# Per-tile pipelining of the row-length and scaling stage of the third graph layer, across the Scalar and Vector engines

A Trainium2 kernel in raw Bass, reviewed for correctness before it was run.

## The reference

~~~python
import numpy as np
import jax
import jax.numpy as jnp
def _softmax(x, axis=-1):
    return jax.nn.softmax(x, axis=axis)
def _gelu(x):
    return jax.nn.gelu(x, approximate=True)
def _silu(x):
    return jax.nn.silu(x)
def _sigmoid(x):
    return jax.nn.sigmoid(x)
def _layernorm(x, axis=-1, eps=1e-05):
    m = jnp.mean(x, axis=axis, keepdims=True)
    v = jnp.var(x, axis=axis, keepdims=True)
    return (x - m) / jnp.sqrt(v + eps)
def _scatter_add(tgt, idx, src, axis=0):
    return tgt.at[idx].add(src)
def _segment_sum(src, seg, n):
    return jax.ops.segment_sum(src, seg, n)
kernel_name = 'mk_gnn_ffn_d2_gnn_r8_1ed52c'
def setup_inputs(seed: int=0):
    np.random.seed(seed)
    _w = jnp.asarray
    def _rec_inputs():
        import jax
        import jax.numpy as jnp
        _gk = jax.random.key(seed)
        x = -0.0003713 + 1 * jax.random.normal(jax.random.fold_in(_gk, 1), (6250, 256), jnp.float32)
        _s = jax.random.randint(jax.random.fold_in(_gk, 2), (50000,), 0, 6250, jnp.int32)
        _d = jax.random.randint(jax.random.fold_in(_gk, 3), (50000,), 0, 6250, jnp.int32)
        _loop = jnp.arange(6250, dtype=jnp.int32)
        src = jnp.concatenate([_s, _d, _loop])
        dst = jnp.concatenate([_d, _s, _loop])
        _o = jnp.argsort(dst, stable=True)
        src = src[_o]
        dst = dst[_o]
        edge_weight = jax.random.uniform(jax.random.fold_in(_gk, 12), (106250,), jnp.float32, 0.0, 0.999998)
        return (x, src, dst, edge_weight)
    x, src, dst, edge_weight = _rec_inputs()
    def _L0_gnn_setup():
        import jax, jax.numpy as jnp
        import numpy as np
        N_NODES = 6250
        N_EDGES = 37500
        D = 256
        EPS = 1e-12
        def _gcn_layer(x, W, b, src, dst, norm, n_nodes):
            xt = x @ W
            msg = xt[src] * norm[:, None]
            agg = jax.ops.segment_sum(msg, dst, num_segments=n_nodes)
            return jax.nn.relu(agg + b)
        key = jax.random.key(seed)
        ks = jax.random.split(key, 10)
        h5_all = jax.random.normal(ks[0], (N_NODES, D), dtype=jnp.float32)
        edge_index = jax.random.randint(ks[1], (2, N_EDGES), 0, N_NODES, dtype=jnp.int64)
        edge_weight = jax.random.uniform(ks[2], (N_EDGES,), dtype=jnp.float32)
        s = 1.0 / np.sqrt(D)
        W6 = jax.random.normal(ks[3], (D, D), dtype=jnp.float32) * s
        b6 = jnp.zeros((D,), dtype=jnp.float32)
        W7 = jax.random.normal(ks[4], (D, D), dtype=jnp.float32) * s
        b7 = jnp.zeros((D,), dtype=jnp.float32)
        Wp = jax.random.normal(ks[5], (D, D), dtype=jnp.float32) * s
        bp = jnp.zeros((D,), dtype=jnp.float32)
        return {'h5_all': h5_all, 'edge_index': edge_index, 'edge_weight': edge_weight, 'W6': W6, 'b6': b6, 'W7': W7, 'b7': b7, 'Wp': Wp, 'bp': bp}
    _L0_gnn_all = _L0_gnn_setup()
    _L0_gnn_in = {k: v for k, v in _L0_gnn_all.items() if k in ('W6', 'b6', 'W7', 'b7', 'Wp', 'bp')}
    del _L0_gnn_all
    def _L0_ffn_setup():
        import math
        import jax, jax.numpy as jnp
        import numpy as np
        CAPACITY_FACTOR = 1.25
        TOP_K = 2
        LN_EPS = 1e-05
        def _layer_norm(x, gamma, beta):
            mu = jnp.mean(x, axis=-1, keepdims=True)
            var = jnp.var(x, axis=-1, keepdims=True)
            return (x - mu) * jax.lax.rsqrt(var + LN_EPS) * gamma + beta
        key = jax.random.key(seed)
        ks = jax.random.split(key, 4)
        B, S, D, F, E = (8, 512, 256, 512, 8)
        x = jax.random.normal(ks[0], (B, S, D), dtype=jnp.float32)
        Wr = jax.random.normal(ks[1], (D, E), dtype=jnp.float32) / np.sqrt(D)
        br = jnp.zeros((E,), jnp.float32)
        W1 = jax.random.normal(ks[2], (E, D, F), dtype=jnp.float32) / np.sqrt(D)
        b1 = jnp.zeros((E, F), jnp.float32)
        W2 = jax.random.normal(ks[3], (E, F, D), dtype=jnp.float32) / np.sqrt(F)
        b2 = jnp.zeros((E, D), jnp.float32)
        gamma = jnp.ones((D,), jnp.float32)
        beta = jnp.zeros((D,), jnp.float32)
        return {'x': x, 'Wr': Wr, 'br': br, 'W1': W1, 'b1': b1, 'W2': W2, 'b2': b2, 'gamma': gamma, 'beta': beta}
    _L0_ffn_all = _L0_ffn_setup()
    _L0_ffn_in = {k: v for k, v in _L0_ffn_all.items() if k in ('Wr', 'br', 'W1', 'b1', 'W2', 'b2', 'gamma', 'beta')}
    del _L0_ffn_all
    def _L1_gnn_setup():
        import jax, jax.numpy as jnp
        import numpy as np
        N = 1250
        E = 37500
        D = 256
        key = jax.random.key(seed)
        k1, k2, k3, k4 = jax.random.split(key, 4)
        x = jax.random.normal(k1, (N, D), dtype=jnp.float32)
        edge_index = jax.random.randint(k2, (2, E), 0, N, dtype=jnp.int32)
        s = 1.0 / np.sqrt(D)
        W1 = jax.random.uniform(k3, (D, D), jnp.float32, -s, s)
        b1 = jnp.zeros((D,), jnp.float32)
        W2 = jax.random.uniform(k4, (D, D), jnp.float32, -s, s)
        b2 = jnp.zeros((D,), jnp.float32)
        return {'x': x, 'W1': W1, 'b1': b1, 'W2': W2, 'b2': b2, 'edge_index': edge_index}
    _L1_gnn_all = _L1_gnn_setup()
    _L1_gnn_in = {k: v for k, v in _L1_gnn_all.items() if k in ('W1', 'b1', 'W2', 'b2')}
    del _L1_gnn_all
    def _L1_ffn_setup():
        import math
        import jax, jax.numpy as jnp
        import numpy as np
        CAPACITY_FACTOR = 1.25
        key = jax.random.key(seed)
        ks = jax.random.split(key, 5)
        B, L, D, F, E = (8, 1024, 256, 1024, 8)
        h = jax.random.normal(ks[0], (B, L, D), dtype=jnp.float32)
        gate_w = jax.random.normal(ks[1], (D, E), dtype=jnp.float32) * 0.02
        gate_b = jnp.zeros((E,), dtype=jnp.float32)
        w1 = jax.random.normal(ks[2], (E, D, F), dtype=jnp.float32) * (1.0 / math.sqrt(D))
        b1 = jnp.zeros((E, F), dtype=jnp.float32)
        w2 = jax.random.normal(ks[3], (E, F, D), dtype=jnp.float32) * (1.0 / math.sqrt(F))
        b2 = jnp.zeros((E, D), dtype=jnp.float32)
        return {'h': h, 'gate_w': gate_w, 'gate_b': gate_b, 'w1': w1, 'b1': b1, 'w2': w2, 'b2': b2}
    _L1_ffn_all = _L1_ffn_setup()
    _L1_ffn_in = {k: v for k, v in _L1_ffn_all.items() if k in ('gate_w', 'gate_b', 'w1', 'b1', 'w2', 'b2')}
    del _L1_ffn_all
    return {'x': x, 'src': src, 'dst': dst, 'edge_weight': edge_weight, 'L0_gnn_W6': _L0_gnn_in['W6'], 'L0_gnn_b6': _L0_gnn_in['b6'], 'L0_gnn_W7': _L0_gnn_in['W7'], 'L0_gnn_b7': _L0_gnn_in['b7'], 'L0_gnn_Wp': _L0_gnn_in['Wp'], 'L0_gnn_bp': _L0_gnn_in['bp'], 'L0_ffn_Wr': _L0_ffn_in['Wr'], 'L0_ffn_br': _L0_ffn_in['br'], 'L0_ffn_W1': _L0_ffn_in['W1'], 'L0_ffn_b1': _L0_ffn_in['b1'], 'L0_ffn_W2': _L0_ffn_in['W2'], 'L0_ffn_b2': _L0_ffn_in['b2'], 'L0_ffn_gamma': _L0_ffn_in['gamma'], 'L0_ffn_beta': _L0_ffn_in['beta'], 'L1_gnn_W1': _L1_gnn_in['W1'], 'L1_gnn_b1': _L1_gnn_in['b1'], 'L1_gnn_W2': _L1_gnn_in['W2'], 'L1_gnn_b2': _L1_gnn_in['b2'], 'L1_ffn_gate_w': _L1_ffn_in['gate_w'], 'L1_ffn_gate_b': _L1_ffn_in['gate_b'], 'L1_ffn_w1': _L1_ffn_in['w1'], 'L1_ffn_b1': _L1_ffn_in['b1'], 'L1_ffn_w2': _L1_ffn_in['w2'], 'L1_ffn_b2': _L1_ffn_in['b2']}
def reference(x, src, dst, edge_weight, L0_gnn_W6, L0_gnn_b6, L0_gnn_W7, L0_gnn_b7, L0_gnn_Wp, L0_gnn_bp, L0_ffn_Wr, L0_ffn_br, L0_ffn_W1, L0_ffn_b1, L0_ffn_W2, L0_ffn_b2, L0_ffn_gamma, L0_ffn_beta, L1_gnn_W1, L1_gnn_b1, L1_gnn_W2, L1_gnn_b2, L1_ffn_gate_w, L1_ffn_gate_b, L1_ffn_w1, L1_ffn_b1, L1_ffn_w2, L1_ffn_b2):
    import jax
    import jax.numpy as jnp
    def _L0_gnn_ref(h5_all, edge_index, edge_weight, W6, b6, W7, b7, Wp, bp):
        import jax, jax.numpy as jnp
        import numpy as np
        N_NODES = 6250
        N_EDGES = 37500
        D = 256
        EPS = 1e-12
        def _gcn_layer(x, W, b, src, dst, norm, n_nodes):
            xt = x @ W
            msg = xt[src] * norm[:, None]
            agg = jax.ops.segment_sum(msg, dst, num_segments=n_nodes)
            return jax.nn.relu(agg + b)
        src, dst = (edge_index[0], edge_index[1])
        deg_out = jax.ops.segment_sum(edge_weight, src, num_segments=N_NODES)
        deg_in = jax.ops.segment_sum(edge_weight, dst, num_segments=N_NODES)
        norm = edge_weight * jax.lax.rsqrt(deg_out[src] * deg_in[dst] + EPS)
        h6 = _gcn_layer(h5_all, W6, b6, src, dst, norm, N_NODES)
        h7 = _gcn_layer(h6, W7, b7, src, dst, norm, N_NODES)
        out = h7 @ Wp + bp
        return out
    def _L0_ffn_ref(x, Wr, br, W1, b1, W2, b2, gamma, beta):
        import math
        import jax, jax.numpy as jnp
        import numpy as np
        CAPACITY_FACTOR = 1.25
        TOP_K = 2
        LN_EPS = 1e-05
        def _layer_norm(x, gamma, beta):
            mu = jnp.mean(x, axis=-1, keepdims=True)
            var = jnp.var(x, axis=-1, keepdims=True)
            return (x - mu) * jax.lax.rsqrt(var + LN_EPS) * gamma + beta
        B, S, D = x.shape
        E = Wr.shape[1]
        N = B * S
        K = TOP_K
        logits = jnp.mean(x, axis=1) @ Wr + br
        routing_weights = jax.nn.softmax(logits, axis=-1)
        capacity = float(math.ceil(N * CAPACITY_FACTOR / E))
        expected_loads = routing_weights.sum(axis=0) * (N / B)
        scale = jnp.where(expected_loads > capacity, capacity / expected_loads, 1.0)
        routing_weights = jax.nn.softmax(routing_weights * scale, axis=-1)
        rw_tok = jnp.broadcast_to(routing_weights[:, None, :], (B, S, E)).reshape(N, E)
        top_w, top_i = jax.lax.top_k(rw_tok, K)
        top_w = jax.nn.softmax(top_w, axis=-1)
        xf = x.reshape(N, D)
        h = jax.nn.gelu(jnp.einsum('nd,edf->enf', xf, W1) + b1[:, None, :], approximate=False)
        y = jnp.einsum('enf,efd->end', h, W2) + b2[:, None, :]
        w_dense = jnp.zeros((N, E), x.dtype).at[jnp.arange(N)[:, None], top_i].add(top_w)
        out = jnp.einsum('ne,end->nd', w_dense, y).reshape(B, S, D)
        out = _layer_norm(out + x, gamma, beta)
        return out
    def _L1_gnn_ref(x, W1, b1, W2, b2, edge_index):
        import jax, jax.numpy as jnp
        import numpy as np
        N = 1250
        E = 37500
        D = 256
        n = x.shape[0]
        loops = jnp.arange(n, dtype=edge_index.dtype)
        src = jnp.concatenate([edge_index[0], loops])
        dst = jnp.concatenate([edge_index[1], loops])
        deg = jax.ops.segment_sum(jnp.ones(src.shape[0], x.dtype), dst, num_segments=n)
        dinv = jnp.where(deg > 0, jax.lax.rsqrt(jnp.maximum(deg, 1e-12)), 0.0)
        norm = dinv[src] * dinv[dst]
        def gcn_conv(h, W, b):
            m = (h @ W)[src] * norm[:, None]
            return jax.ops.segment_sum(m, dst, num_segments=n) + b
        x1 = gcn_conv(x, W1, b1)
        x1 = x1 / jnp.maximum(jnp.linalg.norm(x1, axis=-1, keepdims=True), 1e-12)
        x2 = gcn_conv(x1, W2, b2)
        return x2 + x
    def _L1_ffn_ref(h, gate_w, gate_b, w1, b1, w2, b2):
        import math
        import jax, jax.numpy as jnp
        import numpy as np
        CAPACITY_FACTOR = 1.25
        B, L, D = h.shape
        E = gate_w.shape[1]
        T = B * L
        C = max(1, math.ceil(CAPACITY_FACTOR * T / E))
        x = h.reshape(T, D)
        logits = x @ gate_w + gate_b
        probs = jax.nn.softmax(logits, axis=-1)
        idx = jnp.argmax(probs, axis=-1)
        prb = jnp.take_along_axis(probs, idx[:, None], axis=1)[:, 0]
        one_hot = jax.nn.one_hot(idx, E, dtype=jnp.float32)
        pos = (jnp.cumsum(one_hot, axis=0) * one_hot).sum(-1).astype(jnp.int32) - 1
        kept = pos < C
        pos_safe = jnp.where(kept, pos, C)
        buf = jnp.zeros((E, C, D), dtype=h.dtype).at[idx, pos_safe].set(x, mode='drop')
        hmid = jax.nn.relu(jnp.einsum('ecd,edf->ecf', buf, w1) + b1[:, None, :])
        ybuf = jnp.einsum('ecf,efd->ecd', hmid, w2) + b2[:, None, :]
        pos_g = jnp.minimum(pos, C - 1)
        y_tok = ybuf[idx, pos_g] * (prb * kept)[:, None]
        y = y_tok.reshape(B, L, D)
        y = jnp.nan_to_num(y, nan=0.0, posinf=10000.0, neginf=-10000.0)
        return y
    edge_index = jnp.stack([src, dst])
    x = x + _L0_gnn_ref(_layernorm(x, axis=-1), edge_index, edge_weight, L0_gnn_W6, L0_gnn_b6, L0_gnn_W7, L0_gnn_b7, L0_gnn_Wp, L0_gnn_bp)
    x = x + _L0_ffn_ref(_layernorm(x, axis=-1)[None], L0_ffn_Wr, L0_ffn_br, L0_ffn_W1, L0_ffn_b1, L0_ffn_W2, L0_ffn_b2, L0_ffn_gamma, L0_ffn_beta)[0]
    x = x + _L1_gnn_ref(_layernorm(x, axis=-1), L1_gnn_W1, L1_gnn_b1, L1_gnn_W2, L1_gnn_b2, edge_index)
    x = x + _L1_ffn_ref(_layernorm(x, axis=-1)[None], L1_ffn_gate_w, L1_ffn_gate_b, L1_ffn_w1, L1_ffn_b1, L1_ffn_w2, L1_ffn_b2)[0]
    return x
_drawn_inputs = setup_inputs
def setup_inputs(seed=0):
    import zlib
    import numpy as np
    out = dict(_drawn_inputs(seed))
    spreads = {'L0_gnn_b6': (0.0, 0.1),
     'L0_gnn_b7': (0.0, 0.1),
     'L0_gnn_bp': (0.0, 0.1),
     'L0_ffn_br': (0.0, 0.1),
     'L0_ffn_b1': (0.0, 0.349),
     'L0_ffn_b2': (0.0, 0.1),
     'L0_ffn_gamma': (1.0, 0.2),
     'L0_ffn_beta': (0.0, 0.1),
     'L1_gnn_b1': (0.0, 0.8),
     'L1_gnn_b2': (0.0, 0.1),
     'L1_ffn_gate_b': (0.0, 0.33),
     'L1_ffn_b1': (0.0, 0.8),
     'L1_ffn_b2': (0.0, 0.8)}
    factors = {'L1_gnn_W1': 7.181, 'L1_gnn_W2': 6.131}
    for name, (base, spread) in spreads.items():
        noise = np.random.default_rng([zlib.crc32(name.encode()), seed]).standard_normal(out[name].shape)
        drawn = base * np.exp(spread * noise) if base else spread * noise
        out[name] = jnp.asarray(drawn.astype(out[name].dtype))
    for name, factor in factors.items():
        out[name] = (out[name] * factor).astype(out[name].dtype)
    return out
~~~

## The kernel before

This version passed the check below.

Parts that the change does not touch are left out, as marked.

~~~python
import concourse.bass as bass
from concourse import mybir
from contextlib import ExitStack
N = 6250
D = 256
NE = 106250
P = 128
NT = -(-N // P)
NP = NT * P
LAST = N - (NT - 1) * P
U = 7
RL = 4 * U
GROUPS = ((0, 2), (2, 4), (4, 5), (5, 6), (6, 7))
NI = NT // U
KC = D // P
ROW1 = D + 4
Q = 4
RS_ = 8
PX = (NT - 1) * D // (Q * ROW1)
ROUND = RS_ + PX
PXT = -(-PX * Q * ROW1 // D)
NB = -(-NE // (P * P))
NC = -(-(-(-NE // P)) // 16) * 16
NGR = NC // Q
AHEAD = 4
BEHIND = 5
W = 64
LOW = 64
HIGH = NP // LOW
NPW = NP + W
HB = 8
NBT = NC // HB
PB = 3
FIRST, LAP = 6, 12
assert FIRST + LAP * NI + 4 + U <= NBT
NG = -(-NE // (P * P)) * P // Q
BK = 4
EC = NB * P
# ... lines 39 to 41 left out
CAP = -(-(5 * N) // (4 * E1))
RB = -(-CAP // P)
LASTR = CAP - (RB - 1) * P
HALF = (CAP + 1) // 2
DUMP = E1 * CAP
CLEAR = -(-DUMP // (16 * P))
GT = U * P
DG = D + E1
EPS_LN = 1e-5
EPS_DEG = 1e-12
# ... lines 52 to 69 left out
def gnn_ffn(nc, x, src, dst, edge_weight, W6, b6, W7, b7, Wp, bp, Wr, br, W1a, b1a, W2a, b2a, gamma, beta,
            G1, g1, G2, g2, gate_w, gate_b, w1, b1, w2, b2, out):
    f32, i32, u32, i16, bf16 = (mybir.dt.float32, mybir.dt.int32, mybir.dt.uint32, mybir.dt.int16, mybir.dt.bfloat16)
    ALU, ACT, AX, ENG = mybir.AluOpType, mybir.ActivationFunctionType, mybir.AxisListType, mybir.EngineType
# ... lines 74 to 77 left out
    tab1 = nc.dram_tensor("tab1", [NP, ROW1], f32).ap()
    tab2 = nc.dram_tensor("tab2", [NP, D], f32).ap()
    tab3 = nc.dram_tensor("tab3", [NP, D], f32).ap()
    tab4 = nc.dram_tensor("tab4", [NP, D], f32).ap()
    slots_x = nc.dram_tensor("slots_x", [DUMP + NP, ROW1], f32).ap()
    before_y = nc.dram_tensor("before_y", [NP, D], f32).ap()
    meta_d = nc.dram_tensor("meta_d", [2, EC], f32).ap()
    degrees_d = nc.dram_tensor("degrees_d", [2, NP], f32).ap()
    tab1_v = tab1.rearrange("(h l) d -> l h d", l=LOW)
    ctx = ExitStack()
    with ctx:
        def sb(name, shape, dt=f32):
            return ctx.enter_context(nc.sbuf_tensor(name, shape, dt))
        def sem(name):
            return ctx.enter_context(nc.semaphore(name))
        X = sb("X", [P, NT * D])
        ACC = sb("ACC", [P, (NT + 1) * D])
        WORK = sb("WORK", [P, 14912])
        SRC = sb("SRC", [P, EC], i32)
        DST = sb("DST", [P, EC])
        EW = sb("EW", [P, EC])
        NRM = sb("NRM", [P, EC])
        XIN = sb("XIN", [P, U * D])
        XT = sb("XT", [P, U * D])
        WA = sb("WA", [P, KC * D])
        WBC = sb("WBC", [P, 2 * KC * D])
        BA = sb("BA", [P, D])
        BB = sb("BB", [P, D])
        BC = sb("BC", [P, D])
        GAM = sb("GAM", [P, D])
        BET = sb("BET", [P, D])
        IDN = sb("IDN", [P, P])
        ONE = sb("ONE", [P, P])
        TRI = sb("TRI", [P, P])
        BASE = sb("BASE", [1, NG], i32)
        EXTRA = sb("EXTRA", [1, NG + 1], i32)
        EWX = sb("EWX", [P, 2 * Q])
        SPOT = sb("SPOT", [1, 2 * NG], i32)
        IDX = sb("IDX", [P, Q], i32)
        IOTA = sb("IOTA", [P, P], i16)
        VALID = sb("VALID", [P, NT])
        MV = sb("MV", [P, NT * 2])
        RS = sb("RS", [P, NT])
        SD = sb("SD", [P, NT])
        DINV = sb("DINV", [P, NT])
# ... lines 123 to 126 left out
        SSQ = sb("SSQ", [P, NT])
        NRV = sb("NRV", [P, NT])
        IDS = sb("IDS", [P, NT], i32)
        IDB = sb("IDB", [P, 2 * RB], i32)
        DIE = sb("DIE", [P, 4 * Q])
        DIX = sb("DIX", [P, Q])
        DRX = sb("DRX", [P, Q])
        PRD = sb("PRD", [P, 4 * Q])
        DRT = sb("DRT", [P, 4 * Q])
        DRI = sb("DRI", [P, 4 * Q])
        B7C = sb("B7C", [P, KC])
        RSD = sb("RSD", [P, NT])
        OPR = sb("OPR", [P, NT])
        NMR = sb("NMR", [P, NT])
        EPSL = sb("EPSL", [P, 1])
        EPSD = sb("EPSD", [P, 1])
        ZERO = sb("ZERO", [P, 1])
        SM = sb("SM", [1, 128])
        EXI = sb("EXI", [1, 4], i32)
        WAB = sb("WAB", [P, 2])
        MNT = sb("MNT", [P, KC])
        WRS = sb("WRS", [P, KC * E0])
        GWS = sb("GWS", [P, KC * E1])
        CNT = sb("CNT", [P, NT])
        FILL = sb("FILL", [P, ROW1])
        GBS = sb("GBS", [P, E1])
        GSUM = sb("GSUM", [P, E1])
        B1S = sb("B1S", [P, 2 * FC0])
        B1L = sb("B1L", [P, E1 * FC1])
        PSA = ctx.enter_context(nc.psum_tensor("PSA", [P, 8 * 512], f32))
        PS = [PSA[:, b * 512:(b + 1) * 512] for b in range(8)]
# ... lines 158 to 165 left out
        E_SRC, E_DST = carve(EC).bitcast(i32), carve(EC).bitcast(i32)
        E_W, E_SF, E_DF, T_I = carve(EC), carve(EC), carve(EC), carve(EC).bitcast(i32)
        TEMP = carve(2 * NB)
        S_HI, S_LO = carve(EC), carve(EC)
        LO, HI, LOWW = (carve(2 * HB * width) for width in (LOW, HIGH, LOW))
        STATS = carve(6 * NT)
        assert at[0] <= (NT + 1) * D
        SETS, SET = NGR // RS_, RS_ * Q * W
        SDG = ACC[:, 0:3 * SET]
        ROWS = [WORK[:, j * ROW1:(j + 1) * ROW1] for j in range(RS_ * Q)]
        DEGO = WORK[:, 0:RS_ * Q * ROW1].rearrange("p (j w) -> p j w", w=ROW1)
        ROWS_X = [X[:, j * ROW1:(j + 1) * ROW1] for j in range(PX * Q)]
        DEGO_X = X[:, 0:PX * Q * ROW1].rearrange("p (j w) -> p j w", w=ROW1)
        DIB = WORK[:, RS_ * Q * ROW1:RS_ * Q * ROW1 + NPW]
        DIB_END = DIB[:, NP:NPW]
        DEGROW = DIB[0:2, :]
        assert RS_ * Q * ROW1 + NPW <= 14912
        WB, WC = WBC[:, 0:KC * D], WBC[:, KC * D:2 * KC * D]
        WG = WBC[:, 0:KC * DG]
        REL = WBC[:, 0:EC]
        DOX = NRM[0:LOW, 0:HIGH * 4]
        SEL = [v[:, k * Q * P:(k + 1) * Q * P] for v, n in ((XIN, 3), (XT, 2)) for k in range(n)]
        SELX = XT[:, 2 * Q * P:3 * Q * P]
        DEGS = XT[:, 3 * Q * P:3 * Q * P + Q * W]
        SELD, PLACES = PS[6][:, 0:Q * W], PS[7][:, 0:P]
        NS = len(SEL)
        assert NS > AHEAD
        META = WORK[:, 3 * U * D:3 * U * D + 2 * EC]
        EWO = XT
        GMIN, GMAX = XIN[:, 0:NG], XIN[:, NG:2 * NG]
        EXF = XIN[0:1, 2 * NG:3 * NG + 1]
        SPT = XIN[0:1, 2 * EC - NG:2 * EC].bitcast(i32)
        INT, PART = XIN[:, 0:EC].bitcast(i32), XT[:, 0:EC]
        TT = WORK[:, 0:2 * U * D]
        TU = WORK[:, 2 * U * D:3 * U * D]
        H7T = [WORK[:, 5376 + k * KC * GT:5376 + (k + 1) * KC * GT] for k in range(2)]
        HID = [XIN, XT]
        RUN, RSM = [XIN[:, k * D:(k + 1) * D] for k in range(2)], XIN[:, 2 * D:2 * D + NT]
        RSL, NEG = XIN[:, 3 * D:3 * D + 1], XIN[:, 3 * D + 1:3 * D + 2]
        SFT = [WORK[:, 8960 + k * KC * GT:8960 + (k + 1) * KC * GT] for k in range(2)]
        FT = [WORK[:, 8960 + k * D:8960 + (k + 1) * D] for k in range(BK)]
        XG = [WORK[:, RS_ * Q * ROW1 + k * D:RS_ * Q * ROW1 + (k + 1) * D] for k in range(2)]
# ... lines 208 to 214 left out
        YS = WORK[:, 9780:9780 + 2 * RB * D]
        W1L = ACC[:, 0:2 * KC * F1]
        W2L = ACC[:, 4096:4096 + 2 * FC1 * D]
        RBF = ACC[:, 8192:8192 + 2 * RB * ROW1]
        B2L = [GAM, BET]
        YV, YC, YE = ([XT[:, (3 * k + n) * D:(3 * k + n + 1) * D] for k in range(2)] for n in range(3))
        YM = XT[:, 6 * D:7 * D].bitcast(i32)
        WGT = MV[:, 0:2 * RB]
        NX = NT * E1
        G0 = 8960 + BK * D
        LG, TA, PA, E8, E8I = (WORK[:, G0 + k * NX:G0 + (k + 1) * NX] for k in range(5))
        MX, SE, PRB, IXF, POS, KEP, SLT, DMP, NIDI, NID, DMN = (
            WORK[:, G0 + 5 * NX + k * 64:G0 + 5 * NX + k * 64 + NT] for k in range(11))
        NY = E1 * (NT + len(GROUPS))
        GY = G0 + 5 * NX + 11 * 64
        OH, CU, CUM = (WORK[:, GY + k * NY:GY + (k + 1) * NY] for k in range(3))
        RESET = [WORK[:, GY + 3 * NY + k * 128:GY + 3 * NY + (k + 1) * 128] for k in range(2)]
        assert GY + 3 * NY + 256 <= 14912
        RING = [WORK[:, u * ROW1:(u + 1) * ROW1] for u in range(RL)]
        RINGS = WORK[:, 0:RL * ROW1].rearrange("p (u d) -> p u d", d=ROW1)
# ... lines 235 to 277 left out
        s_v7, s_d7 = sem("variances_of_7"), sem("deviations_of_7")
        s_w2, s_sq, s_nr = sem("second_weights_loaded"), sem("squares_ready"), sem("lengths_ready")
        s_gate, s_pos = sem("rows_times_gate"), sem("positions_read")
        s_n6 = sem("last_scales")
# ... lines 282 to 295 left out
        block = ctx.enter_context(nc.Block())
        TAB1, TAB2, TAB3, TAB4 = range(4)
        NU = 2 * FC0 * 2
        NU1 = FC1 * 2
        PARTS = ((0, RB - 1, P), (RB - 1, RB, LASTR))
        def in_x(layer, g):
            return layer == 0 and g < 2 * ROUND and g % ROUND >= RS_
        def turn_of(layer, g):
            n = NGR * layer + g
# ... lines 305 to 326 left out
        def stage(t):
            s = t % (2 * U)
            return TT[:, s * D:(s + 1) * D]
        def sums(t):
            return ACC[:, t * D:(t + 1) * D]
        def turned(n):
# ... lines 333 to 359 left out
        def _(sp):
# ... lines 361 to 377 left out
            def store_table(k, tab):
                for i in range(NI):
                    b = i % 2
                    for u in range(U):
                        t = U * i + u
                        sp.wait_ge(s_put, NT * k + t + 1)
                        sp.dma_start(tab[t * P:(t + 1) * P, 0:D], sums(t) if k >= TAB3 else stage(t)).then_inc(s_st[b], 16)
                    if i:
                        sp.wait_ge(s_st[1 - b], 16 * U * ((4, 3)[1 - b] * k + (i - 1) // 2 + 1))
# ... lines 387 to 448 left out
            store_table(TAB3, tab3)
            store_table(TAB4, tab4)
            def load_expert(e):
                k = e % 2
# ... lines 453 to 481 left out
        def _(po):
# ... lines 483 to 495 left out
            def gather_edges(layer, tab, width):
                for g in range(NGR):
                    m = turn_of(layer, g)
                    if layer == 0 and g == ROUND:
                        po.wait_ge(s_din, 1)
                        po.memset(SDG, 0.0).then_inc(s_sz, 1)
# ... lines 502 to 561 left out
            gather_wide(tab3, D)
            table_stored(TAB4)
            po.iota(NIDI.bitcast(i32), pattern=[[P, NT]], base=0, channel_multiplier=1).then_inc(s_nid, 1)
            po.iota(E8I.bitcast(i32), pattern=[[0, NT], [1, E1]], base=0, channel_multiplier=0).then_inc(s_nid, 1)
# ... lines 566 to 599 left out
        def _(pe):
# ... lines 601 to 610 left out
            for b in range(NBT):
# ... lines 612 to 614 left out
                for j in range(HB):
                    k = b % 2 * HB + j
                    last = pe.matmul(hsrc, LOWW[:, k * LOW:(k + 1) * LOW], HI[:, k * HIGH:(k + 1) * HIGH],
                                     start=(b == 0 and j == 0), stop=(b == NBT - 1 and j == HB - 1))
                last.then_inc(s_hp, 1)
            def degree_sums(into, weights, chosen):
# ... lines 621 to 625 left out
            for g in range(NGR):
                k, n = divmod(g, RS_)
                if not n and k >= 4:
                    pe.wait_ge(s_da, RS_ * (k - 3))
                if not n % 2:
                    pe.wait_ge(s_sd, g // 2 + 1)
                last = degree_sums(PS[1 + k % 4][0:2, n * W:(n + 1) * W], EWO[:, 2 * Q * g:2 * Q * (g + 1)],
# ... lines 633 to 674 left out
            def gate_step(g):
                n, turn = divmod(g, 3)
                if turn == 1 and n < NT + KC:
                    turn_node(n)
                if turn == 2 and 2 <= n < NT + KC + 3:
                    gate_node(n - 2)
            def sum_edges(layer):
# ... lines 682 to 704 left out
            def turn_sums(t, n):
                if t >= turned(n):
                    pe.wait_ge(s_ft, NT * n + t - turned(n) + 1)
                for c in range(KC):
                    last = pe.transpose(slot_f(t, n)[:, c * P:(c + 1) * P], sums(t)[:, c * P:(c + 1) * P], IDN[:, :])
                last.then_inc(s_tt, 1)
            def tile_products(w, used, taken, n):
# ... lines 712 to 772 left out
            def turn_rows(i):
                for u in range(U):
# ... lines 775 to 778 left out
                    for c in range(KC):
                        last = pe.transpose(slot_t(t)[:, c * P:(c + 1) * P],
                                            HID[i % 2][:, u * D + c * P:u * D + (c + 1) * P], IDN[:, :])
                    last.then_inc(s_xtp, 1)
            def up_products(i):
# ... lines 784 to 808 left out
            for i in range(NI):
                if i:
                    turn_rows(i)
                up_products(i)
                if not i:
                    pe.wait_ge(s_fws, 1)
                down_products(i)
            pe.wait_ge(s_od, NT)
            sum_edges(2)
            pe.wait_ge(s_w2, 64)
            tile_products(WA, s_u5, s_a5, 2)
            pe.wait_ge(s_a5, NT)
            sum_edges(3)
            def positions(j):
# ... lines 823 to 884 left out
        def _(ac):
# ... lines 886 to 891 left out
            def deviation_of_batch(i, n):
                ac.wait_ge(s_vb, NI * n + i + 1)
                ac.activation(SD[:, U * i:U * (i + 1)].rearrange("p (t a) -> p t a", a=1),
                              MV[:, 2 * U * i:2 * U * (i + 1)].rearrange("p (t c) -> p t c", c=2)[:, :, 1:2],
                              ACT.Sqrt, bias=EPSL[:, :]).then_inc(s_sb, 1)
            def normalise_first(t):
                if t >= 2 * U and t % U == 0:
                    ac.wait_ge(s_stg, t - U)
                ac.activation(stage(t), X[:, t * D:(t + 1) * D], ACT.Identity, bias=NMR[:, t:t + 1],
                              scale=RS[:, t:t + 1]).then_inc(s_put, 1)
            for b in range(NBT):
                ac.wait_ge(s_hs, b + 1)
                if b >= 2:
                    ac.wait_ge(s_hp, b - 1)
                for j in range(HB - PB):
                    k, c = b % 2 * HB + j, HB * b + j
                    last = ac.activation(LOWW[:, k * LOW:(k + 1) * LOW], LO[:, k * LOW:(k + 1) * LOW], ACT.Copy,
                                         scale=EW[:, c:c + 1])
                last.then_inc(s_hw, 1)
                i, step = divmod(b - FIRST - LAP, LAP)
                if step == 0 and 0 <= i < NI:
                    deviation_of_batch(i, 0)
                i, step = divmod(b - FIRST - LAP - 4, LAP)
                if 0 <= i < NI and step < U:
                    if not step:
                        ac.wait_ge(s_nmx, i + 1)
                    normalise_first(U * i + step)
            ac.wait_ge(s_metad, 32)
            ac.wait_ge(s_hp, NBT)
            ac.activation(ACC[:, 3 * SET:(NT + 1) * D], ZERO[:, :].to_broadcast([P, (NT + 1) * D - 3 * SET]), ACT.Copy)\
                .then_inc(s_sz, 1)
            def roots(g):
                h = slice(Q * (g % 4), Q * (g % 4 + 1))
                ac.wait_ge(s_prd, g + 1)
                ac.activation(DRT[:, h], PRD[:, h], ACT.Sqrt, bias=EPSD[:, :]).then_inc(s_dr, 1)
            def scale_selection(g):
                ac.wait_ge(s_nm, g + 1)
                for j in range(Q):
                    part = SEL[g % NS][:, j * P:(j + 1) * P]
                    last = ac.activation(part, part, ACT.Copy, scale=NRM[:, Q * g + j:Q * g + j + 1])
                last.then_inc(s_scl, 1)
            def copy_turned(into, t, n):
                ac.wait_ge(s_tt, NT * n + t + 1)
                ac.activation(into, by_block(slot_f(t, n)), ACT.Copy).then_inc(s_ft, 1)
            for g in range(3):
                roots(g)
# ... lines 938 to 946 left out
            with ac.If(window_count(ENG.Activation, NG) > 0):
                with ac.Fori(0, NGR) as g:
                    with ac.If(window_count(ENG.Activation, g) > 0):
                        ac.wait_ge(s_rp, ac.snap(turn))
                        ac.activation(DRT[:, 0:Q], PRD[:, 0:Q], ACT.Sqrt, bias=EPSD[:, :]).then_inc(s_rs, 1)
                        ac.reg_add(turn, turn, 1)
                    ac.nop()
                ac.nop()
            ac.wait_ge(s_cnt, 1)
            ac.activation(DINV[:, :], CNT[:, :], ACT.Sqrt).then_inc(s_root, 1)
            for m in range(NT + BK - 1):
                if m < NT:
# ... lines 959 to 966 left out
                if i >= 2:
                    ac.wait_ge(s_stg, NT * TAB2 + U * (i - 1))
                ac.activation(stage(t), TU[:, t % U * D:(t % U + 1) * D], ACT.Relu).then_inc(s_put, 1)
            ac.wait_ge(s_par, 144)
            def copy_batch(i):
# ... lines 972 to 977 left out
            for n in range(4 * NI):
# ... lines 979 to 982 left out
                ac.activation(H7T[i % 2][:, fo * GT + hf * (GT // 2):fo * GT + (hf + 1) * (GT // 2)],
                              PS[n % 3][:, 0:GT // 2], ACT.Relu, bias=B7C[:, fo:fo + 1]).then_inc(s_h7, 1)
                if n % 4 == 3 and i >= 2:
                    deviation_of_batch(i - 2, 1)
                if n % 4 == 3 and 1 <= i < NI - 1:
                    copy_batch(i + 1)
            for i in range(NI - 2, NI):
# ... lines 990 to 992 left out
            ac.wait_ge(s_e1, 2)
            ac.activation(SM[0:1, 48:56], SM[0:1, 40:48], ACT.Exp, bias=SM[0:1, 3:4]).then_inc(s_x1, 1)
            ac.wait_ge(s_e1, 3)
            ac.activation(SM[0:1, 113:114], SM[0:1, 112:113], ACT.Exp).then_inc(s_x1, 1)
            def copy_rows(i):
                for u in range(U):
                    t = U * i + u
                    ac.wait_ge(s_xtp, t + 1)
                    ac.activation(by_block(XT0)[:, :, u * P:(u + 1) * P], by_block(slot_t(t)), ACT.Copy)\
                        .then_inc(s_xt, 1)
            def gelus(i):
                for q in range(NU):
                    fe, hf = q // 2, q % 2
                    ac.wait_ge(s_up, NU * i + q + 1)
                    ac.activation(H0[:, fe * GT + hf * (GT // 2):fe * GT + (hf + 1) * (GT // 2)],
                                  PS[q % 4][:, 0:GT // 2], ACT.Gelu, bias=B1S[:, fe:fe + 1]).then_inc(s_hid, 1)
            def deviation_of_tiles(n, u0, u1):
                ac.wait_ge(s_v7, n)
                ac.activation(NR7[:, u0:u1].rearrange("p (u a) -> p u a", a=1),
                              MV7[:, 2 * u0:2 * u1].rearrange("p (u c) -> p u c", c=2)[:, :, 1:2],
                              ACT.Sqrt, bias=EPSL[:, :]).then_inc(s_d7, 1)
            copy_rows(0)
            ac.wait_ge(s_fw, 64)
            gelus(0)
            for i in range(1, NI):
                copy_rows(i)
                deviation_of_tiles(i, 0, U)
                gelus(i)
                deviation_of_batch(i - 1, 2)
            deviation_of_tiles(NI, 0, BK)
            deviation_of_tiles(NI + 1, BK, U)
            deviation_of_batch(NI - 1, 2)
            for t in range(NT):
                ac.wait_ge(s_xn, t + 1)
                x_t = X[:, t * D:(t + 1) * D]
                ac.activation(x_t, x_t, ACT.Identity, bias=NMR[:, t:t + 1]).then_inc(s_xb, 1)
            def lengths(i):
                for u in range(U):
                    t = U * i + u
                    ac.wait_ge(s_a5, t + 1)
                    last = ac.activation(TU[:, u * D:(u + 1) * D], HID[i % 2][:, u * D:(u + 1) * D], ACT.Square,
                                         accum_out=SSQ[:, t:t + 1])
                last.then_inc(s_sq, 1)
                ac.wait_ge(s_sq, i + 1)
                ac.activation(NRV[:, U * i:U * (i + 1)], SSQ[:, U * i:U * (i + 1)], ACT.Sqrt).then_inc(s_nr, 1)
            def stage_scaled(i):
                ac.wait_ge(s_nrv, i + 1)
                for u in range(U):
                    t = U * i + u
                    ac.activation(sums(t), HID[i % 2][:, u * D:(u + 1) * D], ACT.Copy, scale=NRV[:, t:t + 1])\
                        .then_inc(s_put, 1)
            lengths(0)
            for i in range(NI):
                if i + 1 < NI:
                    lengths(i + 1)
                stage_scaled(i)
            def copy_last(t):
                if t >= BK:
                    ac.wait_ge(s_u6, t - BK + 1)
                copy_turned(by_block(FT[t % BK]), t, 3)
            def normalise(i):
                deviation_of_batch(i, 3)
                ac.wait_ge(s_n6, i + 1)
                if U * i >= RL:
                    ac.wait_ge(s_sct[U * i % RL // U], 16 * U * (U * i // RL))
                for u in range(U):
                    t = U * i + u
                    ac.activation(RING[t % RL][:, 0:D], X[:, t * D:(t + 1) * D], ACT.Identity, bias=NMR[:, t:t + 1],
                                  scale=RS[:, t:t + 1]).then_inc(s_nrm, 1)
            def exponents(j):
                a, b = U * GROUPS[j][0] * E1, U * GROUPS[j][1] * E1
                ac.wait_ge(s_ei, j + 1)
                ac.activation(TA[:, a:b], TA[:, a:b], ACT.Exp).then_inc(s_eo, 1)
            for n in range(NT + KC):
                ac.wait_ge(s_lt, n + 1)
                if n >= 2:
                    ac.wait_ge(s_gate, n - 1)
                ac.activation(XG[n % 2], slot_n(n), ACT.Copy).then_inc(s_lc, 1)
            ac.wait_ge(s_gate, NT + KC + 1)
            ac.activation(LG, PS[6][:, 0:NX], ACT.Copy).then_inc(s_lc, 1)
            for c in range(KC):
                ac.activation(WG[:, c * DG + D:(c + 1) * DG], slot_g(NT + c), ACT.Copy).then_inc(s_lc, 1)
            ac.activation(GSUM[:, :], slot_g(NT + KC), ACT.Copy).then_inc(s_lc, 1)
            for t in range(BK - 1):
                copy_last(t)
            for t in range(NT):
                if t + BK - 1 < NT:
                    copy_last(t + BK - 1)
                for j, (i0, i1) in enumerate(GROUPS):
                    if t == U * i1 + 2:
                        exponents(j)
                if t % U == U - 1:
                    normalise(t // U)
            exponents(len(GROUPS) - 1)
            for e in range(E1):
                for r in range(RB):
                    ac.wait_ge(s_1t, RB * e + r + 1)
                    if e and r == 0:
                        ac.wait_ge(s_1u, NU1 * e)
                    rows = min(P, CAP - r * P)
                    ac.activation(by_block(XT1)[:, :, r * P:r * P + rows],
                                  by_block(PS[r % BK][:, 0:D])[:, :, 0:rows], ACT.Copy)\
                        .then_inc(s_1x, 1)
                if e:
# ... lines 1097 to 1106 left out
        def _(ve):
# ... lines 1108 to 1179 left out
            for b in range(NBT):
# ... lines 1181 to 1192 left out
                if b in statistics:
                    statistics_of(statistics[b])
                i, turn = divmod(b - FIRST - LAP - 2, LAP)
                if turn == 0 and 0 <= i < NI:
                    scales_of_batch(i)
            ve.wait_ge(s_hp, NBT)
# ... lines 1199 to 1288 left out
            def wide_groups(layer):
                with ve.If(window_count(ENG.DVE, NG) > 0):
                    with ve.Fori(0, NGR) as g:
                        extra = window_count(ENG.DVE, g)
                        with ve.If(extra > 0):
                            base = a_node(first_node(g))
                            chained(ve.tensor_copy(IDX[:, :], edges(SRC, g)))
                            ve.sem_inc(s_ri, 1)
                            if not layer:
                                wide_norms(g, base, extra)
                            chained(ve.tensor_copy(DRX[:, :], edges(DST, g)))
# ... lines 1300 to 1351 left out
            def sum_weighted():
# ... lines 1353 to 1370 left out
                for g in range(NGR):
# ... lines 1372 to 1384 left out
                    if n < NGR:
                        step(degrees_of(DEGS, SELD, window_of(n)))
                        step(place(SEL[n % NS], edges(DST, n)))
                    if not g:
                        ve.wait_ge(s_sz, 2)
                    ve.wait_ge(s_p, g + 1)
# ... lines 1391 to 1421 left out
            def degree_selection(b):
                return ve.tensor_tensor(
                    SDG[:, b % 12 * HB * W:(b % 12 + 1) * HB * W].rearrange("p (j n) -> p j n", n=W),
                    PLACES[:, 0:W].rearrange("p (a n) -> p a n", a=1).to_broadcast([P, HB, W]),
                    by_edge(REL[:, HB * b:HB * (b + 1)]).to_broadcast([P, HB, W]), ALU.is_equal)
            def add_degrees(sums, first):
                nodes = DEGROW[:, bass.ds(first, W)]
                return ve.tensor_tensor(nodes, nodes, sums, ALU.add)
            def wide_degrees():
                with ve.If(window_count(ENG.DVE, NG) > 0):
# ... lines 1432 to 1449 left out
            for g in range(NGR):
                k, n = divmod(g, RS_)
                load_window(g)
                if not n:
                    ve.wait_ge(s_dp, g + RS_)
                if g:
                    ve.wait_ge(s_da, g)
                add_degrees(PS[1 + k % 4][0:2, n * W:(n + 1) * W], window_of(g)).then_inc(s_da, 1)
                if n % 2 and g // 2 + RS_ < NGR // 2:
                    degree_selection(g // 2 + RS_).then_inc(s_sd, 1)
            ve.wait_ge(s_da, NGR)
# ... lines 1461 to 1489 left out
            for t in range(NT):
                ve.wait_ge(s_u2, t + 1)
                if t >= U:
                    ve.wait_ge(s_put, NT * TAB2 + t - U + 1)
                ve.tensor_tensor(TU[:, t % U * D:(t % U + 1) * D], slot_p(t), BA[:, :], ALU.add).then_inc(s_a2, 1)
            def add_bias(t):
                if t < NT:
# ... lines 1497 to 1509 left out
            def add_to_mean(t):
                scale = RSL if t == NT - 1 else RS[:, t:t + 1]
                if t >= 2:
                    ve.wait_ge(s_dv, summed[t - 2])
                run = RUN[t % 2]
                step(ve.scalar_tensor_tensor(run, X[:, t * D:(t + 1) * D], scale, run, ALU.mult, ALU.add))
                summed.append(dve.now())
            def row_stats(t):
# ... lines 1518 to 1524 left out
            for t in range(NT):
                i, u = divmod(t, U)
                ve.wait_ge(s_d3, t + 1)
                x_t = X[:, t * D:(t + 1) * D]
# ... lines 1529 to 1534 left out
                if u == U - 1:
# ... lines 1536 to 1539 left out
                    row_moments(t).then_inc(s_vb, 1)
                if i and not u:
                    scales_of_rows(i - 1)
                if i:
# ... lines 1544 to 1597 left out
            def feed(i):
                for u in range(U):
                    t = U * i + u
                    ve.tensor_scalar(slot(HID[i % 2], u), X[:, t * D:(t + 1) * D], MV[:, 2 * t:2 * t + 1],
                                     RS[:, t:t + 1], ALU.subtract, ALU.mult).then_inc(s_xin, 1)
            feed(0)
# ... lines 1604 to 1622 left out
            def add_biases(i):
                ve.wait_ge(s_xtp, U * (i + 1))
                y, x7 = (v.rearrange("p (u d) -> p u d", d=D) for v in (HID[i % 2][:, :], X[:, U * i * D:U * (i + 1) * D]))
                for v, other in ((y, BC), (x7, BET)):
                    step(ve.tensor_tensor(v, v, other[:, :].rearrange("p (a d) -> p a d", a=1)
                                          .to_broadcast([P, U, D]), ALU.add))
                settle()
            def take(i, u0, u1):
                for u in range(u0, u1):
                    t = U * i + u
                    y = slot(HID[i % 2], u)
                    ve.wait_ge(s_mm, t + 1)
                    ve.tensor_tensor(y, slot_o(t), y, ALU.add).then_inc(s_od, 1)
# ... lines 1636 to 1640 left out
            def finish(i, n, u0, u1):
                ve.wait_ge(s_d7, n)
                step(ve.reciprocal(R7[:, u0:u1], NR7[:, u0:u1]))
                for u in range(u0, u1):
                    y = slot(HID[i % 2], u)
                    last = ve.scalar_tensor_tensor(y, y, MV7[:, 2 * u:2 * u + 1], GAM[:, :], ALU.subtract, ALU.mult)
                step(last)
                settle()
                for u in range(u0, u1):
                    x_t = X[:, (U * i + u) * D:(U * i + u + 1) * D]
                    last = ve.scalar_tensor_tensor(x_t, slot(HID[i % 2], u), R7[:, u:u + 1], x_t, ALU.mult, ALU.add)
                step(last)
                settle()
# ... lines 1654 to 1662 left out
            def stage_third(i):
# ... lines 1664 to 1668 left out
                settle()
                for t in range(U * i, U * (i + 1)):
                    ve.tensor_scalar(sums(t), X[:, t * D:(t + 1) * D], MV[:, 2 * t:2 * t + 1], RSD[:, t:t + 1],
                                     ALU.subtract, ALU.mult).then_inc(s_put, 1)
            add_biases(0)
            for i in range(NI - 1):
                feed(i + 1)
                if i:
                    stage_third(i - 1)
                take(i, 0, U)
                finish(i, i + 1, 0, U).then_inc(s_vb, 1)
                add_biases(i + 1)
            stage_third(NI - 2)
            take(NI - 1, 0, BK)
            step(finish(NI - 1, NI, 0, BK))
            take(NI - 1, BK, U)
            finish(NI - 1, NI + 1, BK, U).then_inc(s_vb, 1)
            stage_third(NI - 1)
            ve.wait_ge(s_w2, 64)
            step(ve.tensor_scalar(OPR[:, :], RS[:, :], 1.0, None, ALU.add))
            step(ve.scalar_tensor_tensor(NMR[:, :].rearrange("p (t a) -> p t a", a=1), means, -1.0,
                                         RS[:, :].rearrange("p (t a) -> p t a", a=1), ALU.mult, ALU.mult))
            settle()
            def begin_node(t):
                if t < NT:
                    x_t = X[:, t * D:(t + 1) * D]
                    ve.scalar_tensor_tensor(x_t, x_t, OPR[:, t:t + 1], BB[:, :], ALU.mult, ALU.add).then_inc(s_xn, 1)
            ve.wait_ge(s_put, NT * (TAB3 + 1))
            sum_edges(2, begin_node)
            def copy_turned(t):
                ve.wait_ge(s_tt, 2 * NT + t + 1)
                if t >= BK:
                    ve.wait_ge(s_u5, t - BK + 1)
                ve.tensor_copy(FT[t % BK], slot_f(t, 2)).then_inc(s_ft, 1)
            def hidden(t):
                i, u = t // U, t % U
                if i >= 2 and not u:
                    ve.wait_ge(s_put, NT * TAB4 + U * (i - 1))
                ve.wait_ge(s_u5, t + 1)
                ve.scalar_tensor_tensor(slot(HID[i % 2], u), slot_p(t), DINV[:, t:t + 1], BA[:, :],
                                        ALU.mult, ALU.add).then_inc(s_a5, 1)
            def length_scales(i):
                ve.wait_ge(s_nr, i + 1)
                nr = NRV[:, U * i:U * (i + 1)]
                step(ve.tensor_scalar(nr, nr, 1e-12, None, ALU.max))
                settle()
                step(ve.reciprocal(nr, nr))
                settle()
                ve.tensor_tensor(nr, nr, DINV[:, U * i:U * (i + 1)], ALU.mult).then_inc(s_nrv, 1)
            for m in range(NT + BK - 1):
                if m < NT:
                    copy_turned(m)
                t = m - BK + 1
                if t >= 0:
                    hidden(t)
                    if t % U == U - 1 and t > U:
                        length_scales(t // U - 1)
            length_scales(NI - 1)
            ve.wait_ge(s_put, NT * (TAB4 + 1))
            def prepare_gating(g):
                if g != RS_:
                    return
                ve.wait_ge(s_nid, 2)
                step(ve.tensor_copy(NID, NIDI.bitcast(i32)))
                step(ve.tensor_copy(E8, E8I.bitcast(i32)))
                ve.memset(ends_of(OH, 0, 0), 0.0)
                for reset in RESET:
                    step(ve.memset(reset, 1.0))
                settle()
                for k in range(2):
                    ends = RESET[k][:, 0:E1 * (U * (k + 1) + 1)].rearrange("p (e s) -> p s e", e=E1)[:, 0:1, :]
                    step(ve.memset(ends, 0.0))
                settle()
                step(ve.tensor_scalar(PA, E8, -1.0, float(E1), ALU.mult, ALU.add))
                step(ve.tensor_scalar(DMP, NID, float(DUMP), None, ALU.add))
                step(ve.tensor_scalar(DMN, NID, float(DUMP + 1), None, ALU.add))
                settle()
            sum_edges(3, prepare_gating)
            ve.wait_ge(s_xb, NT)
            def by_tile(v, t0, t1):
                return v[:, t0 * E1:t1 * E1].rearrange("p (t e) -> p t e", e=E1)
            def spread(v, t0, t1):
                return v[:, t0:t1].rearrange("p (t a) -> p t a", a=1).to_broadcast([P, t1 - t0, E1])
            def choose(j):
                t0, t1 = (U * i for i in GROUPS[j])
                ve.wait_ge(s_n6, GROUPS[j][1])
                lg, ta, oh = by_tile(LG, t0, t1), by_tile(TA, t0, t1), chosen_of(OH, j)
                sums_8, bias_8 = (v[:, :].rearrange("p (a e) -> p a e", a=1).to_broadcast([P, t1 - t0, E1])
                                  for v in (GSUM, GBS))
                step(ve.tensor_tensor(ta, spread(NMR, t0, t1), sums_8, ALU.mult))
                step(ve.tensor_tensor(lg, lg, spread(RS, t0, t1), ALU.mult))
                settle()
# ... lines 1761 to 1827 left out
            for t in range(NT):
                i, u = divmod(t, U)
                ve.wait_ge(s_u6, t + 1)
                if not t:
                    ve.wait_ge(s_lc, NT + KC + 4)
                x_t, lg_t = X[:, t * D:(t + 1) * D], LG[:, t * E1:(t + 1) * E1]
                step(ve.scalar_tensor_tensor(lg_t, slot_6(t)[:, D:DG], DINV[:, t:t + 1], lg_t, ALU.mult, ALU.add))
                ve.scalar_tensor_tensor(x_t, slot_6(t)[:, 0:D], DINV[:, t:t + 1], x_t, ALU.mult, ALU.add)\
                    .then_inc(s_a6, 1)
                if u == 0 and i:
                    scales(i - 1)
                if u:
# ... lines 1840 to 1891 left out
_INS = ['x', 'src', 'dst', 'edge_weight', 'L0_gnn_W6', 'L0_gnn_b6', 'L0_gnn_W7', 'L0_gnn_b7', 'L0_gnn_Wp', 'L0_gnn_bp',
# ... lines 1893 to 1895 left out
def kernel(**inputs):
# ... lines 1897 to 1902 left out
    for name in _INS:
        a = _np.ascontiguousarray(inputs[name])
        arrays[f"in_{name}"] = a
        args.append(nc.dram_tensor(f"in_{name}", a.shape, _mybir.dt.from_np(a.dtype), kind="ExternalInput").ap())
    args.append(nc.dram_tensor("out_x", (N, D), _mybir.dt.float32, kind="ExternalOutput").ap())
# ... lines 1908 to 1911 left out
~~~

## The change

After the first convolution of the second graph block, each row is divided by its length and staged as the fourth table. The rewrite takes this stage from batches of seven tiles to single tiles. The Scalar engine squares tile `t` and then stages tile `t - 9`. The Vector engine computes a batch's scales two tiles into the next batch, and it reuses a `HID` slot as soon as the tile that held it has been staged. The aim is to remove the stalls at batch edges so that table stores and products flow steadily.

~~~diff
--- before.py
+++ after.py
@@ -1025,28 +1025,28 @@
             for t in range(NT):
                 ac.wait_ge(s_xn, t + 1)
                 x_t = X[:, t * D:(t + 1) * D]
                 ac.activation(x_t, x_t, ACT.Identity, bias=NMR[:, t:t + 1]).then_inc(s_xb, 1)
-            def lengths(i):
-                for u in range(U):
-                    t = U * i + u
-                    ac.wait_ge(s_a5, t + 1)
-                    last = ac.activation(TU[:, u * D:(u + 1) * D], HID[i % 2][:, u * D:(u + 1) * D], ACT.Square,
-                                         accum_out=SSQ[:, t:t + 1])
-                last.then_inc(s_sq, 1)
-                ac.wait_ge(s_sq, i + 1)
-                ac.activation(NRV[:, U * i:U * (i + 1)], SSQ[:, U * i:U * (i + 1)], ACT.Sqrt).then_inc(s_nr, 1)
-            def stage_scaled(i):
-                ac.wait_ge(s_nrv, i + 1)
-                for u in range(U):
-                    t = U * i + u
-                    ac.activation(sums(t), HID[i % 2][:, u * D:(u + 1) * D], ACT.Copy, scale=NRV[:, t:t + 1])\
-                        .then_inc(s_put, 1)
-            lengths(0)
-            for i in range(NI):
-                if i + 1 < NI:
-                    lengths(i + 1)
-                stage_scaled(i)
+            def square(t):
+                i, u = divmod(t, U)
+                ac.wait_ge(s_a5, t + 1)
+                ac.activation(TU[:, u * D:(u + 1) * D], HID[i % 2][:, u * D:(u + 1) * D], ACT.Square,
+                              accum_out=SSQ[:, t:t + 1]).then_inc(s_sq, 1)
+                if u == U - 1:
+                    ac.wait_ge(s_sq, t + 1)
+                    ac.activation(NRV[:, U * i:U * (i + 1)], SSQ[:, U * i:U * (i + 1)], ACT.Sqrt).then_inc(s_nr, 1)
+            def stage_scaled(t):
+                i, u = divmod(t, U)
+                if not u:
+                    ac.wait_ge(s_nrv, i + 1)
+                ac.activation(sums(t), HID[i % 2][:, u * D:(u + 1) * D], ACT.Copy, scale=NRV[:, t:t + 1])\
+                    .then_inc(s_put, 1)
+            for t in range(NT):
+                square(t)
+                if t >= U + 2:
+                    stage_scaled(t - U - 2)
+            for t in range(NT - U - 2, NT):
+                stage_scaled(t)
             def copy_last(t):
                 if t >= BK:
                     ac.wait_ge(s_u6, t - BK + 1)
                 copy_turned(by_block(FT[t % BK]), t, 3)
@@ -1701,10 +1701,10 @@
                     ve.wait_ge(s_u5, t - BK + 1)
                 ve.tensor_copy(FT[t % BK], slot_f(t, 2)).then_inc(s_ft, 1)
             def hidden(t):
                 i, u = t // U, t % U
-                if i >= 2 and not u:
-                    ve.wait_ge(s_put, NT * TAB4 + U * (i - 1))
+                if i >= 2:
+                    ve.wait_ge(s_put, NT * TAB4 + t - 2 * U + 1)
                 ve.wait_ge(s_u5, t + 1)
                 ve.scalar_tensor_tensor(slot(HID[i % 2], u), slot_p(t), DINV[:, t:t + 1], BA[:, :],
                                         ALU.mult, ALU.add).then_inc(s_a5, 1)
             def length_scales(i):
@@ -1720,9 +1720,9 @@
                     copy_turned(m)
                 t = m - BK + 1
                 if t >= 0:
                     hidden(t)
-                    if t % U == U - 1 and t > U:
+                    if t % U == 1 and t > U:
                         length_scales(t // U - 1)
             length_scales(NI - 1)
             ve.wait_ge(s_put, NT * (TAB4 + 1))
             def prepare_gating(g):
~~~

## The check

The check is the build for the chip, then a run in the instruction-level simulator with its race detector on. The run must end, and the outputs must be finite and agree with the reference within bounds. The ways it can end:

A. it passes
B. a data race: two accesses to the same memory (SBUF, PSUM or DRAM) that nothing orders, a PSUM bank conflict among them
C. a semaphore race: a wait that different increments can meet, or an increment or clear that is not ordered with a wait and can change what the wait sees
D. deadlock or hang: instructions wait on each other for ever, whether the build finds the cycle, the simulator stops, or the run times out
E. NaN or inf turns up in an output or on the way
F. wrong values: finite, but they differ from the reference by more than the check allows
G. a read of memory that was never written or still holds another tile's data, or an access out of bounds
H. the build refuses the kernel: no space, an operand or instruction that the hardware rules do not allow, or a check of the builder such as low-precision accumulation
I. the chip stops the program with an error

## The review, before the run

Constants: `NT` = 49, `U` = 7, `NI` = 7, `BK` = 4, and `NT * TAB4` = 147.

**Deadlock between Scalar and Vector (highest risk).**
- Scalar trip `t` runs `square(t)`, which needs `hidden(t)`, and then `stage_scaled(t - 9)`.
- Vector's `hidden(t)` for `t >= 14` waits `s_put >= 147 + t - 13`, which means `stage_scaled(t - 14)`. Scalar runs that in trip `t - 5`, and the trip needs only `hidden(t - 5)`. Five tiles of slack remain.
- `if t % U == 1 and t > U` fires at 8, 15, 22, 29, 36 and 43, giving `length_scales` 0 to 5. The call after the loop gives 6.
- `length_scales(i)` follows `hidden(7i+8)` and waits `s_nr >= i+1`. That increment comes from the square root in Scalar trip `7i+6`, already fed by `hidden(7i+6)`.
- `stage_scaled(7i)` waits `s_nrv >= i+1` in trip `7i+9`. It sits behind `square(7i+9)`, whose `hidden(7i+9)` comes after `length_scales(i)` in Vector order. That `hidden` waits for `stage_scaled(7i-5)`, from trip `7i+4`.
- Tail: trip 48 stages tile 39, and the last loop stages 40 to 48. Tile 42 waits `s_nrv >= 7`, which follows `hidden(48)` and the last square root.
- PE depends on Vector's `s_ft` and `s_a5` here, and the visible code shows no Scalar dependency for it in this phase. No cycle closes.

**`HID` slots.** `hidden(t)` overwrites what `hidden(t - 14)` wrote. Its readers are `square(t-14)` and `stage_scaled(t-14)`. The new wait is exactly that tile's `s_put`. The square is also ordered through `s_sq`, the square root, `s_nr` and `s_nrv`. The condition is now `i >= 2` for every `u`, so no slot goes without its wait. Tiles 0 to 13 rely on the same `s_u5` order as before.

**`s_sq` count.** Every square now increments, and the wait is `s_sq >= t+1` at `u == U - 1`: 7, 14, …, 49. Both sides changed together. Only Scalar is seen to increment or wait on it.

**`s_put` count.** There are still 49 increments, in tile order, from one engine. TAB3's 49 are complete before this phase (`ve.wait_ge(s_put, NT * (TAB3 + 1))`), so a count of 148 or more can only come from this stage. The SP store waits `NT * k + t + 1`, and the final Vector wait of 196 is met.

**`NRV` and `SSQ`.** Each column of `SSQ` is written once, and the square root reads its batch after the `s_sq` wait. Vector rewrites that slice of `NRV` after `s_nr`. `stage_scaled` waits `s_nrv` on the first tile of a batch, and the six others follow in order. A `Copy` without an accumulator output between two squares does not touch `SSQ`.

**`TU`.** `square(t)` overwrites scratch from `square(t-7)`, and the previous batch's `s_sq` wait separates them. `TU` lies inside the gather rows (WORK columns 3584 to 5375). Pool's layer-3 gather comes after `table_stored(TAB4)`, hence after every `s_put` and every square.

**`sums(t)`.** PE transposes it before `s_u5`, then comes `hidden(t)`, then `s_a5`, then `square(t)`; the overwrite follows nine tiles later. The store DMA reads after `s_put`.

**Reuse of `XIN`/`XT` by `SEL` in `sum_edges(3)`.** Still behind `ve.wait_ge(s_put, NT * (TAB4 + 1))`.

**PSUM.** `slot_p` and `slot_f` keep their `s_u5`, `s_a5`, `s_tt` and `s_ft` waits. No new access is added.

**Build and numerics.** Operands, shapes and functions are the same as before. Only order changes, so values should be identical. `step`/`settle` follow emission order on Vector, and moving `length_scales` keeps that order consistent.

Least trusted: the coupling of the lag of `U + 2`, the trigger `t % U == 1` and the wait on `t - 2 * U + 1`. A Scalar lag of 8 would still be legal (tile `7i` staged in trip `7i+8`), and the chosen 9 leaves one tile more.

Chances: A 94%, B 2%, C 1%, D 1.5%, E 0.2%, F 0.6%, G 0.3%, H 0.3%, I 0.1%.

Forecast: A.

## The result

The version passed the check. It also gave the right result on a Trainium2 chip.

## An earlier try

An earlier version of this change failed with a semaphore race:

~~~text
SemaphoreRace: DVE (I-50076) increments semaphore 148:tile_staged from 189 to 190 and is not ordered after SP (I-567)'s wait for it >= 187, which can be met by Activation (I-27520) (incremented it to 187) and also by this update: on hardware the wait may pass after either.
~~~

From that version to this one:

~~~diff
--- before.py
+++ after.py
@@ -1038,19 +1038,19 @@
                 i, u = divmod(t, U)
                 if not u:
                     ac.wait_ge(s_nrv, i + 1)
                 ac.activation(sums(t), HID[i % 2][:, u * D:(u + 1) * D], ACT.Copy, scale=NRV[:, t:t + 1])\
                     .then_inc(s_put, 1)
             for t in range(NT):
                 square(t)
                 if t >= U + 2:
                     stage_scaled(t - U - 2)
-            for t in range(NT - U - 2, NT - 3):
+            for t in range(NT - U - 2, NT):
                 stage_scaled(t)
             def copy_last(t):
                 if t >= BK:
                     ac.wait_ge(s_u6, t - BK + 1)
                 copy_turned(by_block(FT[t % BK]), t, 3)
             def normalise(i):
                 deviation_of_batch(i, 3)
                 ac.wait_ge(s_n6, i + 1)
                 if U * i >= RL:
@@ -1718,22 +1718,18 @@
             for m in range(NT + BK - 1):
                 if m < NT:
                     copy_turned(m)
                 t = m - BK + 1
                 if t >= 0:
                     hidden(t)
                     if t % U == 1 and t > U:
                         length_scales(t // U - 1)
             length_scales(NI - 1)
-            ve.wait_ge(s_nrv, NI)
-            for t in range(NT - 3, NT):
-                ve.tensor_scalar(sums(t), slot(HID[t // U % 2], t % U), NRV[:, t:t + 1], None, ALU.mult)\
-                    .then_inc(s_put, 1)
             ve.wait_ge(s_put, NT * (TAB4 + 1))
             def prepare_gating(g):
                 if g != RS_:
                     return
                 ve.wait_ge(s_nid, 2)
                 step(ve.tensor_copy(NID, NIDI.bitcast(i32)))
                 step(ve.tensor_copy(E8, E8I.bitcast(i32)))
                 ve.memset(ends_of(OH, 0, 0), 0.0)
                 for reset in RESET:
~~~

## Which parts matter

Each of these was run through the same check:

- the change without its part at lines 1029 to 1048 (from `def lengths(i):`) of the kernel before: passed the check
- the change without its part at lines 1705 to 1706 (from `if i >= 2 and not u:`) of the kernel before: deadlocked ("DeadlockException: Deadlock detected! / simulate(): machine quiescent with 20 timeline(s) still parked — deadlock: /   core 0 I-20807: parked on SemWait { wait: SyncWait { sync_type: semaphore, id: 199, ant_name: Some("transposed_sums_copied"), wait_mode: sem_ge_imm, wait_value: Some(117), wait_reg: None }, receive_overhead_ns: 12 }")
- the change without its part at lines 1724 to 1724 (from `if t % U == U - 1 and t > U:`) of the kernel before: passed the check

## Why

**One counter, one incrementing engine.** The store reads tile `t` after `sp.wait_ge(s_put, NT * k + t + 1)`. A bare count names a tile only if the increments arrive in tile order. In this version all 49 come from `stage_scaled` on the Scalar engine, in tile order. The closing loop `for t in range(NT - U - 2, NT):` stages tiles 40 to 48.

The earlier try shows what breaks this. There the Scalar engine stopped at tile 45, and the Vector engine staged 46 to 48 and also incremented `s_put`. The wait for 187 is `147 + 39 + 1`, so it is tile 39's wait.

Tile 39 is staged in trip 48, after that trip's square root. That root also releases the last `length_scales`, and then the Vector tail. Tiles up to 38 come before the root and give 186. The next increment could therefore be the Scalar engine's for tile 39 or a Vector one. The checker named exactly that wait.

**The wait in `hidden` must match the lag.** `hidden(t)` rewrites the `HID` slot of tile `t - 14`. Its wait `NT * TAB4 + t - 2 * U + 1` asks for that tile and no more. That tile is staged in Scalar trip `t - 5`, whose square needs only `hidden(t - 5)`, earlier in Vector order.

The run with the old wait left in deadlocked, and the numbers show why:
- `hidden(14)` then waits for 154, so tiles 0 to 6 must all be staged.
- Tile 6 is staged in trip 15, behind `square(14)`, which needs `hidden(14)`. The Scalar engine parks at `square(14)` with tiles 0 to 4 staged, a count of 152.
- On the Vector engine `hidden(14)` comes in trip `m` = 17, after `copy_turned(17)` and before `copy_turned(18)`. The parked wait for "transposed_sums_copied" at 117 is `98 + 19`, tile 18's copy if that name is `s_ft`. So that waiter sits downstream of the cycle.

**Where `length_scales` is called has room.** The new place is after `hidden(7i+8)`, the old after `hidden(7i+13)`. The run with the old place passed. `hidden(7i+13)` needs tile `7i - 1`, staged in trip `7i+8`, before the Scalar engine reaches its `s_nrv` wait in trip `7i+9`. By the code the call may not move past `hidden(7i+14)`, where that tile exists: `hidden(7i+14)` needs tile `7i`, which needs those scales, so a call after it would close a cycle (not run).

**The new Vector lines also hold under the batched Scalar code.** The run without the Scalar part passed. There a whole batch is staged after the next batch's squares, which need only `hidden` up to `7i+13`. So the new wait fits both Scalar schedules, and the old wait fits only the batched one.

**Squares and root.** Each square now increments `s_sq`, and the root waits `ac.wait_ge(s_sq, t + 1)`: 7, 14, up to 49. Leaving that wait at `i + 1` would have let the first root's wait pass after one completed square, with nothing to show that the other six `SSQ` columns were written (not run). The same wait separates reuses of `TU` across batches.

**Not settled.** No timing is shown, so whether the finer steps help is open. The lag of `U + 2` was not varied. By the code, 14 would close a cycle and 5 would put the `s_nrv` wait ahead of the root it needs (neither run).

## On a chip

The version gave the right result on a Trainium2 chip, so this is settled for the run made; that rests on the reported result. The Trainium skill's page "VectorE: DVE Perf Modes" reports that a ScalarE accumulator output used with no semaphore as the next instruction's `scale` was read stale on trn2. Here the code puts the `s_sq` wait between the accumulating squares and the root that reads `SSQ`.

## The review in hindsight

The forecast was right. Two steps decided it. One is "`hidden(t)` for `t >= 14` waits `s_put >= 147 + t - 13`, which means `stage_scaled(t - 14)`", followed by the count that Scalar reaches that tile in trip `t - 5`. The deadlock with the old wait confirms that this was the line to count. The other is "There are still 49 increments, in tile order, from one engine", which is the property the earlier try lacked.

The closing judgement of least trust is broader than the runs support. It ties the lag, the trigger `t % U == 1` and the wait on `t - 2 * U + 1` together. The trigger can go back to its old place and the kernel still passes; the dependence the runs show is that the per-tile Scalar part needs the new wait in `hidden`. The review could have seen this by asking how late `length_scales(i)` may come: before `hidden(7i+14)`, which the old trigger still meets.

## What to carry to other kernels

When a batched producer becomes a per-tile pipeline with a lag, recount every wait that guards slot reuse. A wait for a whole batch can demand a tile that the producer stages only after a square that needs the waiter's own output. When a semaphore's value stands for a tile number, check that its increments come in tile order, and that none from a second engine can meet a wait meant for the first engine's increment. Leaving out each part of a change in turn can show which lines must move together.
